# A change to a kernel

A Trainium2 kernel in Tile. Each change is traced through the code before it is run; then its result is given, and at the end why.

## The inputs

From the reference program:

~~~python
kernel_name = 'mk_recurrent_d1_jaxref_r2_0768df'
_drawn_inputs = setup_inputs
def setup_inputs(seed: int=0):
    np.random.seed(seed)
    _w = jnp.asarray
    def _L0_attn_setup():
        import jax, jax.numpy as jnp
        import numpy as np
        B, T, D, R = (8, 1024, 1024, 4)
        key = jax.random.key(seed)
        ks = jax.random.split(key, 9)
        u = jax.random.normal(ks[0], (B, T, D), dtype=jnp.float32)
        a = 3.0 + 0.2 * jax.random.uniform(ks[1], (D,), dtype=jnp.float32)
        b = 0.02 * jax.random.normal(ks[2], (D,), dtype=jnp.float32)
        c = 0.02 * jax.random.normal(ks[3], (D,), dtype=jnp.float32)
        d = 0.02 * jax.random.normal(ks[4], (D,), dtype=jnp.float32)
        gate_w = jax.random.normal(ks[5], (D, D), dtype=jnp.float32) / np.float32(np.sqrt(D))
        gate_b = jnp.zeros((D,), dtype=jnp.float32)
        d_lr_u = 0.02 * jax.random.normal(ks[6], (D, R), dtype=jnp.float32)
        d_lr_v = 0.02 * jax.random.normal(ks[7], (R, D), dtype=jnp.float32)
        return {'u': u, 'a': a, 'b': b, 'c': c, 'd': d, 'gate_w': gate_w, 'gate_b': gate_b, 'd_lr_u': d_lr_u, 'd_lr_v': d_lr_v}
    _L0_attn_in = _L0_attn_setup()
    def _L0_ffn_setup():
        import jax, jax.numpy as jnp
        import numpy as np
        TOP_K = 2
        key = jax.random.key(seed)
        ks = jax.random.split(key, 5)
        B, S, D, INTER, E = (4, 1024, 1024, 1024, 8)
        x = jax.random.normal(ks[0], (B, S, D), dtype=jnp.float32)
        w1 = jax.random.normal(ks[1], (INTER, D), dtype=jnp.float32) * (1.0 / np.sqrt(D))
        w3 = jax.random.normal(ks[2], (INTER, INTER), dtype=jnp.float32) * (1.0 / np.sqrt(INTER))
        w2 = jax.random.normal(ks[3], (D, INTER), dtype=jnp.float32) * (1.0 / np.sqrt(INTER))
        wr = jax.random.normal(ks[4], (E, D), dtype=jnp.float32) * (1.0 / np.sqrt(D))
        return {'x': x, 'w1': w1, 'w3': w3, 'w2': w2, 'wr': wr}
    _L0_ffn_in = _L0_ffn_setup()
    _d = {'L0_attn_u': _L0_attn_in['u'], 'L0_attn_a': _L0_attn_in['a'], 'L0_attn_b': _L0_attn_in['b'], 'L0_attn_c': _L0_attn_in['c'], 'L0_attn_d': _L0_attn_in['d'], 'L0_attn_gate_w': _L0_attn_in['gate_w'], 'L0_attn_gate_b': _L0_attn_in['gate_b'], 'L0_attn_d_lr_u': _L0_attn_in['d_lr_u'], 'L0_attn_d_lr_v': _L0_attn_in['d_lr_v'], 'L0_ffn_w1': _L0_ffn_in['w1'], 'L0_ffn_w3': _L0_ffn_in['w3'], 'L0_ffn_w2': _L0_ffn_in['w2'], 'L0_ffn_wr': _L0_ffn_in['wr']}
    _x0 = _d['L0_attn_u']
    _d['L0_attn_u'] = jax.random.normal(jax.random.fold_in(jax.random.key(seed), 1), (4, 1024, 1024), dtype=_x0.dtype)
    del _x0
    return _d
def setup_inputs(seed=0):
    import zlib
    import numpy as np
    out = dict(_drawn_inputs(seed))
    spreads = {'L0_attn_gate_b': (0.0, 0.8)}
    factors = {'L0_attn_a': 8.0,
     'L0_attn_b': 8.0,
     'L0_attn_c': 8.0,
     'L0_attn_gate_w': 4.385,
     'L0_attn_d_lr_u': 8.0,
     'L0_attn_d_lr_v': 8.0,
     'L0_ffn_w1': 7.842,
     'L0_ffn_w3': 2.955,
     'L0_ffn_wr': 8.0}
    for name, (base, spread) in spreads.items():
        noise = np.random.default_rng([zlib.crc32(name.encode()), seed]).standard_normal(out[name].shape)
        drawn = base * np.exp(spread * noise) if base else spread * noise
        out[name] = jnp.asarray(drawn.astype(out[name].dtype))
    for name, factor in factors.items():
        out[name] = (out[name] * factor).astype(out[name].dtype)
    return out
~~~

## The kernel

This version passes the check below.

~~~python
import heapq
from collections import deque
from contextlib import ExitStack
import concourse.bass as bass
import concourse.tile as tile
from concourse import mybir
from concourse.masks import make_identity
from concourse._compat import with_exitstack
F32 = mybir.dt.float32
I32 = mybir.dt.int32
U32 = mybir.dt.uint32
AF = mybir.ActivationFunctionType
ALU = mybir.AluOpType
AX = mybir.AxisListType
P = 128
Q = 256
SB = 4 * Q
@with_exitstack
def kernel_body(
    ctx: ExitStack,
    tc: tile.TileContext,
    x: bass.AP,
    xT: bass.AP,
    vecs: bass.AP,
    gw: bass.AP,
    lr_u: bass.AP,
    lr_v: bass.AP,
    w1: bass.AP,
    w3: bass.AP,
    w2: bass.AP,
    wr: bass.AP,
    out: bass.AP,
    T: int,
):
    NTOK, D = x.shape
    KD = D // P
    CG = wr.shape[2]
    E = 8
    R = lr_u.shape[2]
    NS = NTOK // SB
    H = 512
    NT = SB // P
    EPS = 1e-5
    HB = ((0, 0), (0, 1), (1, 0), (1, 1))
    class Pinned:
        def __init__(self, engine):
            self.engine = engine
        def __getattr__(self, name):
            f = getattr(self.engine, name)
            def call(*args, **kwargs):
                r = f(*args, **kwargs)
                tc.keep_in_program_order(r)
                return r
            return call
    nc = tc.nc
    pe, dve, act, pool, sync = (
        Pinned(e) for e in (nc.tensor, nc.vector, nc.scalar, nc.gpsimd, nc.sync)
    )
    const = ctx.enter_context(tc.tile_pool(name="const", bufs=1))
    sp = ctx.enter_context(tc.tile_pool(name="sp", bufs=1))
    cp = ctx.enter_context(tc.tile_pool(name="cp", bufs=2))
    dramp = ctx.enter_context(tc.tile_pool(name="dramp", bufs=1, space=bass.MemoryType.DRAM))
    ps_x = ctx.enter_context(tc.tile_pool(name="ps_x", bufs=2, space=bass.MemoryType.PSUM))
    ps_z = ctx.enter_context(tc.tile_pool(name="ps_z", bufs=2, space=bass.MemoryType.PSUM))
    ps_y = ctx.enter_context(tc.tile_pool(name="ps_y", bufs=1, space=bass.MemoryType.PSUM))
    ps_sm = ctx.enter_context(tc.tile_pool(name="ps_sm", bufs=1, space=bass.MemoryType.PSUM))
    ps_acc = ctx.enter_context(tc.tile_pool(name="ps_acc", bufs=1, space=bass.MemoryType.PSUM))
    class Held:
        def __init__(self, home, uses):
            self.home, self.uses = home, uses
            self.tile = home.popleft()
        def __getitem__(self, key):
            return self.tile[key]
        def drop(self):
            assert self.uses > 0
            self.uses -= 1
            if self.uses == 0:
                self.home.append(self.tile)
    NB, NQ = 21, 14
    blocks = deque(
        const.tile([P, 4, 2 * Q], F32, tag=f"b{i}", name=f"b{i}") for i in range(NB)
    )
    quarters = deque(
        const.tile([P, 2 * Q], F32, tag=f"q{i}", name=f"q{i}") for i in range(NQ)
    )
    def block(uses=1):
        return Held(blocks, uses)
    def quarter(uses=1):
        return Held(quarters, uses)
    ident = const.tile([P, P], F32, tag="ident", name="ident")
    make_identity(nc, ident)
    ones = const.tile([P, P], F32, tag="ones", name="ones")
    pool.memset(ones, 1.0)
    sel = const.tile([P, E], F32, tag="sel", name="sel")
    ids_i = const.tile([P, E], I32, tag="ids_i", name="ids_i")
    nc.gpsimd.iota(ids_i, pattern=[[1, E]], base=0, channel_multiplier=0)
    ids = const.tile([P, E], F32, tag="ids", name="ids")
    wr_sb = const.tile([P, KD, CG], F32, tag="wr", name="wr_sb")
    vec_sb = const.tile([P, 5, KD], F32, tag="vec", name="vec_sb")
    lru_sb = const.tile([P, KD, R], F32, tag="lru", name="lru_sb")
    usum = const.tile([P, KD, T // H], F32, tag="usum", name="usum")
    ug8 = const.tile([P, KD, E], F32, tag="ug8", name="ug8")
    y = const.tile([P, KD, E], F32, tag="y", name="y")
    acc = [ps_acc.tile([P, H], F32, tag=f"acc{n}", name=f"acc{n}") for n in range(2)]
    todo = []
    seq = [0]
    def at(place, f, *args):
        seq[0] += 1
        heapq.heappush(todo, (place, seq[0], f, args))
    def run_todo(place):
        while todo and todo[0][0] <= place:
            p, _, f, args = heapq.heappop(todo)
            g = f(*args)
            if hasattr(g, "__next__"):
                resume(p, g)
    def resume(p, g):
        step = next(g, None)
        if step is not None:
            at(p + step, resume, p + step, g)
    order = {"u": (1, 2, 5, 6, 7, 4, 3), "m": (1, 5, 6, 2, 7, 4, 3)}
    line = []
    for i in order["u"]:
        line += [("u", 0, i, i == 1), ("g", 0, i, i == 1)]
    line += [("m", 0, i, False) for i in order["m"]]
    for sb in range(1, NS):
        line += [("u", sb, i, False) for i in order["u"]]
        line += [("m", sb, i, False) for i in order["m"]]
    start = {}
    n = 0
    for kind, sb, i, plain in line:
        start[kind, sb, i] = n
        n += 8 if plain else 7
    END = n
    xn = {}
    gates = {}
    def load_xn(sb, I, J, uses):
        t = block(uses)
        sync.dma_start(t.tile, xT[sb, I, J])
        xn[sb, I, J] = t
    def scales(v, w):
        sd = sp.tile([P, w], F32, tag=f"sd{w}", name="sd")
        act.activation(sd, v, AF.Sqrt)
        r0 = sp.tile([P, w], F32, tag=f"r{w}", name="r0")
        dve.reciprocal(r0, sd)
        e = sp.tile([P, w], F32, tag=f"e{w}", name="e")
        dve.tensor_mul(e, r0, r0)
        dve.tensor_mul(e, e, v)
        dve.tensor_scalar(e, e, -0.5, 1.5, ALU.mult, ALU.add)
        return r0, e
    def part(t, a):
        return t[:, 2 * a : 2 * a + 2, :].rearrange("p b (k n) -> p (b k) n", n=Q)
    bc0 = {}
    def stats0(I, a, xb):
        mv = sp.tile([P, 2, 2], F32, tag="mv", name=f"mv_{I}{a}")
        for tt in range(2):
            xt = xb[:, 2 * tt : 2 * tt + 2, :]
            bn = sp.tile([P, 2, nc.vector.BN_STATS_DIM], F32, tag=f"bn{tt}", name=f"bn_{I}{a}{tt}")
            for n in range(2):
                dve.bn_stats(bn[:, n, :], xt[:, n, :])
            dve.bn_aggr(mv[:, tt, :], bn)
        xb.drop()
        v = sp.tile([P, 2], F32, tag="v2", name=f"v_{I}{a}")
        dve.tensor_scalar(v, mv[:, :, 1], EPS, None, ALU.add)
        dg = quarter()
        for tt in range(2):
            dve.tensor_scalar(
                dg[:, tt * P : (tt + 1) * P], ident, mv[:, tt, 0:1], None, ALU.mult
            )
        if I == 0:
            bc = acc[a].rearrange("p (s n) -> p s n", s=2)
        else:
            bc = ps_sm.tile([P, 2, Q], F32, tag="sm", name=f"bc_{I}{a}")
        pe.matmul(bc[:, 0, :], ones, dg[:, 0:Q], start=True, stop=True, skip_group_check=True)
        r0, e = scales(v, 2)
        dve.tensor_mul(e, e, r0)
        for tt in range(2):
            dve.tensor_scalar(
                dg[:, (2 + tt) * P : (3 + tt) * P], ident, e[:, tt : tt + 1], None, ALU.mult
            )
        pe.matmul(bc[:, 1, :], ones, dg[:, Q : 2 * Q], start=True, stop=True, skip_group_check=True)
        dg.drop()
        bc0[I, a] = bc
    def norm0(I, a, J):
        p = part(xn[0, I, J], a)
        bc = bc0[I, a]
        dve.tensor_tensor(p, p, bc[:, 0:1, :].to_broadcast([P, 4, Q]), ALU.subtract)
        dve.tensor_tensor(p, p, bc[:, 1:2, :].to_broadcast([P, 4, Q]), ALU.mult)
    def stats(sb, bcs):
        sums = sp.tile([P, NT], F32, tag="sums", name=f"sums_{sb}")
        sq = sp.tile([P, NT], F32, tag="sq", name=f"sq_{sb}")
        st = sp.tile([P, 2, NT], F32, tag="st", name=f"st_{sb}")
        xbs = []
        for n in range(NT // 2):
            xb = block()
            row = sb * SB + n * 2 * P
            sync.dma_start(
                xb.tile.rearrange("p (t h) d -> p t (h d)", t=2),
                x[row : row + 2 * P, :].rearrange("(t p) d -> p t d", p=P),
            )
            if n == 0:
                yield 4
            else:
                yield 1
            for tt in range(2):
                t = 2 * n + tt
                xt = xb[:, 2 * tt : 2 * tt + 2, :].rearrange("p h d -> p (h d)")
                act.activation(xt, xt, AF.Identity, accum_out=sums[:, t : t + 1])
                yield 0.5
                dve.tensor_scalar(
                    st[:, 0, t : t + 1], sums[:, t : t + 1], -1.0 / D, None, ALU.mult
                )
                yield 0.5
                act.activation(
                    xt, xt, AF.Square, bias=st[:, 0, t : t + 1], accum_out=sq[:, t : t + 1]
                )
                yield 1
            xb.drop()
        yield 1
        v = sp.tile([P, NT], F32, tag="v8", name=f"v_{sb}")
        dve.tensor_scalar(v, sq, 1.0 / D, EPS, ALU.mult, ALU.add)
        r0, e = scales(v, NT)
        yield 1
        dve.tensor_mul(st[:, 1, :], r0, e)
        ts = ps_sm.tile([2 * NT, P], F32, tag="sm", name=f"ts_{sb}")
        yield 1
        pe.transpose(ts, st.rearrange("p s t -> p (s t)"), ident)
        stT = sp.tile([2 * NT, P], F32, tag="stT", name=f"stT_{sb}")
        yield 1
        dve.tensor_copy(stT, ts)
        flat = dramp.tile([2 * NT, P], F32, tag=f"flat_{sb}", name=f"flat_{sb}")
        yield 0.5
        sync.dma_start(flat, stT)
        bc = block(16)
        sync.dma_start(
            bc.tile.rearrange("p (s h) n -> p s (h n)", s=2),
            flat.rearrange("(o s t) p -> o s (t p)", o=1, s=2).to_broadcast([P, 2, SB]),
        )
        bcs[sb] = bc
    def norm(sb, bcs):
        bc = bcs[sb]
        for I, J in HB:
            for a in range(2):
                p = part(xn[sb, I, J], a)
                m = bc[:, I : I + 1, a * Q : (a + 1) * Q].to_broadcast([P, 4, Q])
                r = bc[:, 2 + I : 3 + I, a * Q : (a + 1) * Q].to_broadcast([P, 4, Q])
                pool.tensor_tensor(p, p, m, ALU.add)
                bc.drop()
                yield 1.5
                dve.tensor_tensor(p, p, r, ALU.mult)
                bc.drop()
                yield 0.5
    def route(sb):
        plT = ps_sm.tile([P, Q], F32, tag="sm", name=f"plT_{sb}")
        for k in range(KD):
            J, b, kt = k // 4, k // 2 % 2, k % 2
            for g in range(4):
                I, a = g // 2, g % 2
                pe.matmul(
                    plT[g * CG : (g + 1) * CG, :],
                    wr_sb[:, k, :],
                    xn[sb, I, J][:, 2 * a + b, kt * Q : (kt + 1) * Q],
                    start=(k == 0),
                    stop=(k == KD - 1),
                )
            if k % 2:
                yield 1
        for IJ in HB:
            xn[(sb,) + IJ].drop()
        lgT = sp.tile([P, Q], F32, tag="lgT", name=f"lgT_{sb}")
        dve.tensor_copy(lgT, plT)
        yield 1
        pl = ps_sm.tile([P, 2, P], F32, tag="sm", name=f"pl_{sb}")
        for h in range(2):
            pe.transpose(pl[:, h, :], lgT[:, h * P : (h + 1) * P], ident)
        yield 1
        N8 = 8
        lg = sp.tile([P, N8, E], F32, tag="lg", name=f"lg_{sb}")
        for h in range(2):
            dve.tensor_copy(
                lg.rearrange("p (g h) e -> p g h e", h=2)[:, :, h, :],
                pl[:, h, :].rearrange("p (g e) -> p g e", e=CG)[:, :, 0:E],
            )
        mx = sp.tile([P, N8, 8], F32, tag="mx", name=f"mx_{sb}")
        ix = sp.tile([P, N8, 8], U32, tag="ix", name=f"ix_{sb}")
        for t in range(N8):
            dve.max(mx[:, t, :], lg[:, t, :])
            dve.max_index(ix[:, t, :], mx[:, t, :], lg[:, t, :])
            if t % 2:
                yield 1
        ixf = sp.tile([P, N8, 2], F32, tag="ixf", name=f"ixf_{sb}")
        dve.tensor_copy(ixf, ix[:, :, 0:2])
        df = sp.tile([P, N8], F32, tag="df", name=f"df_{sb}")
        dve.tensor_sub(df, mx[:, :, 0], mx[:, :, 1])
        yield 1
        g = sp.tile([P, 2, N8], F32, tag="g", name=f"g_{sb}")
        act.activation(g[:, 0, :], df, AF.Sigmoid)
        act.activation(g[:, 1, :], df, AF.Sigmoid, scale=-1.0)
        oh = sp.tile([P, 2, N8, E], F32, tag="oh", name=f"oh_{sb}")
        c = cp.tile([P, N8, CG], F32, tag="C", name=f"C_{sb}")
        pool.memset(c, 0.0)
        for j in range(2):
            dve.tensor_tensor(
                oh[:, j],
                ids.unsqueeze(1).to_broadcast([P, N8, E]),
                ixf[:, :, j : j + 1].to_broadcast([P, N8, E]),
                ALU.is_equal,
            )
            yield 1
            dve.tensor_mul(
                oh[:, j], oh[:, j], g[:, j, :].unsqueeze(2).to_broadcast([P, N8, E])
            )
            yield 1
        dve.tensor_add(c[:, :, 0:E], oh[:, 0], oh[:, 1])
        gates[sb] = c
    raw = {1: (0, 0), 2: (1, 0), 3: (1, 1)}
    weights = {"w1": w1, "gw": gw, "w3": w3}
    kept = {}
    op_t = {}
    op_ts = {}
    T_OF = ((1, 0, None), (3, None, 0), (3, 1, None), (2, None, 1))
    T_AT = (1, 2, 4, 6)
    def load_w(name, KN, uses):
        t = block(uses)
        sync.dma_start(t.tile, weights[name][KN])
        return t
    def t_sum(o, t, s, j):
        p, q, e = T_OF[j]
        pool.tensor_tensor(o.tile, t[:, p], t[:, q] if q is not None else s[e].tile, ALU.subtract)
    def keep_quarter(name, i, j, o):
        d = dramp.tile([P, 2 * Q], F32, tag=f"{name}_{i}_{j}", name=f"{name}_{i}_{j}")
        sync.dma_start(d, o.tile)
        kept[name, i, j] = d
        o.drop()
    def keep_block(name, i, t):
        d = dramp.tile([P, 4, 2 * Q], F32, tag=f"{name}_T{i}", name=f"{name}_T{i}")
        sync.dma_start(d, t.tile)
        kept[name, i] = d
        t.drop()
    def fresh_sums(kind, i, t, keep, lead):
        name = {"u": "w1", "g": "gw"}[kind]
        s = []
        place = start[kind, 0, i] - lead
        for j in range(4):
            o = quarter(1 + (j < 2) + keep)
            t_sum(o, t, s, j)
            s.append(o)
            if j in (1, 3):
                s[(j - 1) // 2 if j == 1 else 1].drop()
            op_ts[kind, 0, i, j] = o
            if keep:
                at(start[kind, 0, i] + 2 * T_AT[j], keep_quarter, name, i, j, o)
            if j < 3:
                yield (T_AT[j + 1] - T_AT[j]) * 2
        t.drop()
    def sub(eng, out, p, q, n=2):
        for h in range(0, 4, 4 // n):
            eng.tensor_tensor(
                out[:, h : h + 4 // n], p[:, h : h + 4 // n], q[:, h : h + 4 // n], ALU.subtract
            )
            yield 1
    def load_kept(kind, sb, i):
        name = {"u": "w1", "m": "w3"}[kind]
        t = block()
        sync.dma_start(t.tile, weights[name][raw[i]] if i in raw else kept[name, i])
        op_t[kind, sb, i] = t
    def load_kept_sum(kind, sb, i, j):
        o = quarter()
        sync.dma_start(o.tile, kept[{"u": "w1", "m": "w3"}[kind], i, j])
        op_ts[kind, sb, i, j] = o
    def first_weights(kind, name):
        keep = name == "w1"
        def S(i):
            return start[kind, 0, i]
        b = {}
        def load(key, KN, uses):
            b[key] = load_w(name, KN, uses)
        def one():
            op_t[kind, 0, 1] = b[1]
        def kept_sums_1():
            s = []
            for j in range(4):
                o = quarter(1 + (j < 2))
                t_sum(o, b[1], s, j)
                s.append(o)
                if j == 1:
                    s[0].drop()
                if j == 3:
                    s[1].drop()
                at(S(1) + 12 + 3 * j, keep_quarter, name, 1, j, o)
                yield 3
            b[1].drop()
        def two():
            op_t[kind, 0, 2] = b[2]
        def five():
            yield from sub(pool, b[5], b[5], b[1])
            b[1].drop()
            op_t[kind, 0, 5] = b[5]
            if keep:
                keep_block(name, 5, b[5])
        def six():
            yield from sub(dve, b[6], b[6], b[5])
            b[5].drop()
            op_t[kind, 0, 6] = b[6]
            if keep:
                keep_block(name, 6, b[6])
        def seven():
            yield from sub(pool, b[7], b[6], b[7])
            b[6].drop()
            op_t[kind, 0, 7] = b[7]
            if keep:
                keep_block(name, 7, b[7])
        def four():
            yield from sub(dve, b[4], b[4], b[6])
            b[6].drop()
            op_t[kind, 0, 4] = b[4]
            if keep:
                keep_block(name, 4, b[4])
        def three():
            op_t[kind, 0, 3] = b[3]
        off = 0 if kind == "u" else 1
        load(1, (0, 0), 2 + keep)
        one()
        if keep:
            at(S(1) + 2, kept_sums_1)
        at(-20 + off, lambda: load(2, (1, 0), 2))
        at(-19, two)
        at(-12 + off, lambda: load(5, (0, 1), 3 + keep))
        at(S(5) - 20, five)
        at(2 + off, lambda: load(6, (1, 1), 4 + keep))
        at(S(6) - 16, six)
        at(S(6) - 3 + off, lambda: load(7, (0, 0), 2 + keep))
        at(S(7) - 12, seven)
        at(S(6) + 3 + off, lambda: load(4, (1, 0), 2 + keep))
        at(S(7) - 4, four)
        at(S(3) - 14, lambda: load(3, (1, 1), 2))
        at(S(3) - 13, three)
        for i in order["u"][1:]:
            lead = 6
            at(S(i) + 2 - lead, lambda i=i: fresh_sums(kind, i, op_t[kind, 0, i], keep, lead))
    def prepare_w3(place, step):
        def sums(i, t):
            s = []
            for j in range(4):
                o = quarter(1 + (j < 2))
                t_sum(o, t, s, j)
                s.append(o)
                if j == 1:
                    s[0].drop()
                if j == 3:
                    s[1].drop()
                at(now[0] + 2, keep_quarter, "w3", i, j, o)
                now[0] += step
                yield step
            t.drop()
        def wait(p):
            now[0] += p
            return p
        def diff(out, p, q):
            for h in range(4):
                pool.tensor_tensor(out[:, h], p[:, h], q[:, h], ALU.subtract)
                yield wait(step)
        now = [place]
        b1 = load_w("w3", (0, 0), 2)
        t1 = load_w("w3", (0, 1), 3)
        yield wait(5)
        yield from sums(1, b1)
        yield from diff(t1, t1, b1)
        b1.drop()
        keep_block("w3", 5, t1)
        t2 = load_w("w3", (1, 1), 4)
        yield from sums(5, t1)
        yield from diff(t2, t2, t1)
        t1.drop()
        keep_block("w3", 6, t2)
        b2 = load_w("w3", (1, 0), 1)
        yield from sums(6, t2)
        t3 = load_w("w3", (0, 0), 2)
        yield from sums(2, b2)
        yield from diff(t3, t2, t3)
        t2.drop()
        keep_block("w3", 7, t3)
        t4 = load_w("w3", (1, 0), 2)
        yield from sums(7, t3)
        yield from diff(t4, t4, t2)
        t2.drop()
        keep_block("w3", 4, t4)
        b3 = load_w("w3", (1, 1), 1)
        yield from sums(4, t4)
        yield from sums(3, b3)
    S_OF = {
        1: (0, 0),
        2: (0, 1),
        4: (1, 1),
        5: "s1",
        6: "s2",
        3: "s4",
        7: "s3",
    }
    left = {}
    left_q = {}
    A_AT = (1, 2, 4, 5)
    def s1(kind, sb, n):
        a21, a22 = left[kind, sb, (1, 0)], left[kind, sb, (1, 1)]
        o = block(1 + n)
        for q in (3, 0, 1, 2):
            dve.tensor_tensor(o[:, q], a21[:, q], a22[:, q], ALU.add)
            if q == 0:
                yield 0.5
        a21.drop()
        a22.drop()
        left[kind, sb, "s1"] = o
    def s2(kind, sb, n):
        p, a11 = left[kind, sb, "s1"], left[kind, sb, (0, 0)]
        o = block(2 * n)
        for q in (2, 3, 0, 1):
            dve.tensor_tensor(o[:, q], p[:, q], a11[:, q], ALU.subtract)
            if q == 3:
                yield 0.5
        p.drop()
        a11.drop()
        left[kind, sb, "s2"] = o
    def s4(kind, sb, n):
        o, a12 = left[kind, sb, "s2"], left[kind, sb, (0, 1)]
        for h in (2, 0):
            dve.tensor_tensor(
                o[:, h : h + 2], a12[:, h : h + 2], o[:, h : h + 2], ALU.subtract
            )
            yield 1
        a12.drop()
        left[kind, sb, "s4"] = o
    def s3(kind, sb, n):
        a11, a21 = left[kind, sb, (0, 0)], left[kind, sb, (1, 0)]
        o = block(n)
        for h in (2, 0):
            dve.tensor_tensor(
                o[:, h : h + 2], a11[:, h : h + 2], a21[:, h : h + 2], ALU.subtract
            )
            yield 1
        a11.drop()
        a21.drop()
        left[kind, sb, "s3"] = o
    def left_sums(kind, sb, i, n):
        a = left[kind, sb, S_OF[i]]
        s = []
        for j in range(4):
            o = quarter(n + (1, 1, 0, 0)[j])
            if j == 0:
                pool.tensor_tensor(o.tile, a[:, 2], a[:, 3], ALU.add)
            elif j == 1:
                pool.tensor_tensor(o.tile, s[0].tile, a[:, 0], ALU.subtract)
                s[0].drop()
            elif j == 2:
                pool.tensor_tensor(o.tile, a[:, 0], a[:, 2], ALU.subtract)
            else:
                pool.tensor_tensor(o.tile, a[:, 1], s[1].tile, ALU.subtract)
                s[1].drop()
            s.append(o)
            left_q[kind, sb, i, j] = o
            if j < 3:
                yield 2 * (A_AT[j + 1] - A_AT[j])
    def small(ps, A, B, start, stop, rows_first):
        for mt in range(2):
            for kt in range(2):
                w, m = (A, B) if rows_first else (B, A)
                pe.matmul(
                    ps[:, mt * Q : (mt + 1) * Q],
                    w[:, kt * Q + mt * P : kt * Q + (mt + 1) * P],
                    m[:, kt * Q : (kt + 1) * Q],
                    start=(start and mt == 0 and kt == 0),
                    stop=(stop and mt == 1 and kt == 1),
                    skip_group_check=True,
                )
    tiles = {}
    class Half:
        def __init__(self, kind, sb, i, plain):
            self.kind, self.sb, self.i, self.plain = kind, sb, i, plain
            self.tag = f"{kind}{sb}_{i}"
            self.rows_first = kind == "m"
        def begin(self):
            kind, sb, i = self.kind, self.sb, self.i
            src = kind if kind != "g" else "u"
            self.A = left[src, sb, S_OF[i]]
            self.src = src
            self.t = op_t[kind, sb, i]
            self.X = ps_x.tile([P, 2 * Q], F32, tag="X", name=f"X_{self.tag}")
            self.Z = ps_z.tile([P, 2 * Q], F32, tag="Z", name=f"Z_{self.tag}")
            self.prev, self.dst = targets(kind, sb, i)
        def first(self, q, ps):
            if self.prev is None:
                act.copy(self.dst[:, q], ps)
            else:
                dve.tensor_add(self.dst[:, q], ps, self.prev[:, q])
            if self.plain:
                self.whole(q)
        def more(self, q, ps):
            dve.tensor_add(self.dst[:, q], ps, self.dst[:, q])
            self.whole(q)
        def whole(self, q):
            whole(self.kind, self.sb, self.i, q)
        def step(self, n):
            if n == 0:
                self.begin()
            A, t = self.A, self.t
            ts = [op_ts.get((self.kind, self.sb, self.i, j)) for j in range(4)]
            s = [left_q.get((self.src, self.sb, self.i, j)) for j in range(4)]
            def go(ps, a, b, start, stop):
                small(ps, a, b, start, stop, self.rows_first)
            if self.plain:
                q = n // 2
                ps = self.X if q % 2 == 0 else self.Z
                go(ps, A[:, q // 2 * 2 + n % 2], t[:, n % 2 * 2 + q % 2], n % 2 == 0, n % 2 == 1)
                if n % 2:
                    self.first(q, ps)
            elif n == 0:
                go(self.X, A[:, 0], t[:, 0], True, False)
                self.first(0, self.X)
            elif n == 1:
                go(self.Z, s[0].tile, ts[0].tile, True, False)
                self.first(3, self.Z)
                s[0].drop()
                ts[0].drop()
            elif n == 2:
                go(self.X, s[1].tile, ts[1].tile, False, False)
                self.first(1, self.X)
                s[1].drop()
                ts[1].drop()
            elif n == 3:
                Y = ps_y.tile([P, 2 * Q], F32, tag="Y", name=f"Y_{self.tag}")
                go(Y, A[:, 1], t[:, 2], True, True)
                self.more(0, Y)
            elif n == 4:
                go(self.X, s[2].tile, ts[2].tile, False, False)
                self.more(3, self.X)
                s[2].drop()
                ts[2].drop()
            elif n == 5:
                go(self.Z, s[3].tile, t[:, 3], False, True)
                self.more(1, self.Z)
                s[3].drop()
            elif n == 6:
                go(self.X, A[:, 3], ts[3].tile, False, True)
                self.first(2, self.X)
                self.whole(2)
                ts[3].drop()
            if n == (7 if self.plain else 6):
                self.A.drop()
                t.drop()
    def targets(kind, sb, i):
        T = tiles
        k = (kind, sb)
        uses = {"u": {"c11": 3, "c12": 2, "c21": 2, "c22": 2}}.get(kind, {})
        def new(name):
            T[k + (name,)] = block(uses.get(name, 1))
            return T[k + (name,)]
        early2 = order["u" if kind == "g" else kind].index(2) < order[
            "u" if kind == "g" else kind
        ].index(6)
        if i == 1:
            return None, new("c21" if early2 else "c11")
        if i == 5:
            return None, new("c22")
        if i == 2:
            if early2:
                return T[k + ("c21",)], new("c11")
            return T[k + ("c11",)], T[k + ("c11",)]
        if i == 6:
            c12 = new("c12")
            if early2:
                return T[k + ("c21",)], T[k + ("c21",)]
            return T[k + ("c11",)], new("c21")
        if i == 3:
            return T[k + ("c12",)], T[k + ("c12",)]
        return T[k + ("c21",)], T[k + ("c21",)]
    def whole(kind, sb, i, q):
        k = (kind, sb)
        if i == 6:
            c12, c21, c22 = (tiles[k + (n,)] for n in ("c12", "c21", "c22"))
            dve.tensor_add(c12[:, q], c22[:, q], c21[:, q])
        elif i == 7:
            c21, c22 = (tiles[k + (n,)] for n in ("c21", "c22"))
            dve.tensor_add(c22[:, q], c22[:, q], c21[:, q])
            done(kind, sb, 1, 1, q, c22)
        elif i == 2:
            done(kind, sb, 0, 0, q, tiles[k + ("c11",)])
        elif i == 4:
            done(kind, sb, 1, 0, q, tiles[k + ("c21",)])
        elif i == 3:
            done(kind, sb, 0, 1, q, tiles[k + ("c12",)])
    here = [0]
    def done(kind, sb, I, J, q, c):
        if kind == "u":
            act.activation(c[:, q], c[:, q], AF.Silu)
            if q == 2:
                left["m", sb, (I, J)] = c
        elif kind == "m":
            act.activation(c[:, q], c[:, q], AF.Silu)
            if q == 2:
                at(here[0] + 3, scatter, sb, I, J, c)
        elif q == 2:
            at(here[0] + 1, gated, sb, I, J, c)
    def scatter(sb, I, J, c):
        for a in range(2):
            for mt in range(2):
                g = a * 2 + mt
                pe.matmul(
                    acc[J][g * CG : (g + 1) * CG, :],
                    gates[sb][:, I * 4 + g, :],
                    c[:, 2 * a : 2 * a + 2, mt * Q : (mt + 1) * Q],
                    start=(sb, I, J) in scattered_first,
                    stop=(sb, I, J) in scattered_last,
                )
        c.drop()
    scattered_first = ((0, 0, 0), (0, 1, 1))
    scattered_last = ((NS - 1, 1, 0), (NS - 1, 0, 1))
    def gated(sb, I, J, c):
        xb = xn[sb, I, J]
        for b in range(2):
            for mt in range(2):
                m = J * 4 + b * 2 + mt
                def piece(t):
                    return t.tile.rearrange("p (a b) (m n) -> p a b m n", b=2, n=Q)[:, :, b, mt, :]
                act.activation(piece(c), piece(c), AF.Sigmoid, bias=vec_sb[:, 4, m : m + 1])
                yield 1
                dve.scalar_tensor_tensor(
                    piece(c),
                    piece(c),
                    1.0,
                    piece(xb),
                    ALU.mult,
                    ALU.mult,
                    accum_out=usum[:, m, sb * 2 + I : sb * 2 + I + 1],
                )
                if sb == 0 and I == 0:
                    dve.tensor_copy(ug8[:, m, :], piece(c)[:, 0, 0:E])
                yield 0.5
        xb.drop()
        c.drop()
    def recurrence():
        av, bv, cv, dv = (vec_sb[:, i, :] for i in range(4))
        lrv = block()
        lrv_sb = lrv.tile.rearrange("p a n -> p (a n)")[0:R, 0:D]
        sync.dma_start(lrv_sb, lr_v)
        um = const.tile([P, KD], F32, tag="um", name="um")
        dve.tensor_reduce(um, usum, AX.X, ALU.add)
        dve.tensor_scalar(um, um, 1.0 / T, None, ALU.mult)
        yield 2
        pr = ps_sm.tile([R, 1], F32, tag="sm", name="pr")
        for k in range(KD):
            pe.matmul(pr, lru_sb[:, k, :], um[:, k : k + 1], start=(k == 0), stop=(k == KD - 1))
        yield 2
        rk = const.tile([R, 1], F32, tag="rk", name="rk")
        dve.tensor_copy(rk, pr)
        yield 2
        pd = ps_sm.tile([P, KD], F32, tag="sm", name="pd")
        for m in range(KD):
            pe.matmul(pd[:, m : m + 1], lrv_sb[:, m * P : (m + 1) * P], rk, start=True, stop=True)
        lrv.drop()
        yield 2
        deff = const.tile([P, KD], F32, tag="deff", name="deff")
        dve.scalar_tensor_tensor(deff, pd, 1.0 / max(1.0, float(R)), dv, ALU.mult, ALU.add)
        aa = const.tile([P, KD], F32, tag="aa", name="aa")
        act.activation(aa, av, AF.Tanh)
        yield 1
        first = const.tile([P, KD], F32, tag="first", name="first")
        dve.tensor_scalar(first, aa, 1e-6, None, ALU.max)
        dve.reciprocal(first, first)
        dve.tensor_mul(first, first, aa)
        def along(v):
            return v.unsqueeze(2).to_broadcast([P, KD, E])
        yield 1
        bu = const.tile([P, KD, E], F32, tag="bu", name="bu")
        dve.tensor_mul(bu, ug8, along(bv))
        dve.tensor_mul(bu[:, :, 0], bu[:, :, 0], first)
        yield 1
        aab = const.tile([P, KD, E], F32, tag="aab", name="aab")
        dve.tensor_copy(aab, along(aa))
        s = const.tile([P, KD, E], F32, tag="s", name="s")
        for k in range(KD):
            if k % 2 == 0:
                yield 1
            dve.tensor_tensor_scan(s[:, k, :], aab[:, k, :], bu[:, k, :], 0.0, ALU.mult, ALU.add)
        yield 1
        dve.tensor_mul(s, s, along(cv))
        yield 1
        dve.tensor_mul(y, ug8, along(deff))
        yield 1
        dve.tensor_add(y, y, s)
    x0 = {}
    def load_x0(I, a):
        xb = block()
        row = I * H + a * 2 * P
        sync.dma_start(
            xb.tile.rearrange("p (t h) d -> p t (h d)", t=2),
            x[row : row + 2 * P, :].rearrange("(t p) d -> p t d", p=P),
        )
        x0[I, a] = xb
    def consts():
        sync.dma_start(wr_sb, wr)
        sync.dma_start(vec_sb, vecs)
        sync.dma_start(lru_sb, lr_u)
        dve.tensor_reduce(
            sel, ident.rearrange("p (g e) -> p e g", e=CG)[:, 0:E, :], AX.X, ALU.add
        )
        dve.tensor_copy(ids, ids_i)
    def copy_rows(n):
        lo = max(n * 2 * P, E)
        sync.dma_start(out[lo : (n + 1) * 2 * P, :], x[lo : (n + 1) * 2 * P, :])
    USES = {(0, 0): 4, (0, 1): 3, (1, 0): 3, (1, 1): 3}
    G = {(0, 0): 2, (0, 1): 2, (1, 0): 1, (1, 1): 2}
    load_x0(0, 0)
    load_x0(0, 1)
    load_xn(0, 0, 0, USES[0, 0] + G[0, 0])
    first_weights("u", "w1")
    first_weights("g", "gw")
    at(-25, load_xn, 0, 0, 1, USES[0, 1] + G[0, 1])
    at(-18, load_x0, 1, 0)
    at(-17, load_x0, 1, 1)
    at(-16, load_xn, 0, 1, 0, USES[1, 0] + G[1, 0])
    at(-15, load_xn, 0, 1, 1, USES[1, 1] + G[1, 1])
    at(-10, lambda: stats0(0, 0, x0[0, 0]))
    at(-9, norm0, 0, 0, 0)
    at(-8, lambda: stats0(0, 1, x0[0, 1]))
    at(-7, norm0, 0, 1, 0)
    at(1, norm0, 0, 0, 1)
    at(3, norm0, 0, 1, 1)
    at(5, lambda: stats0(1, 0, x0[1, 0]))
    at(8, norm0, 1, 0, 0)
    at(10, norm0, 1, 0, 1)
    at(12, lambda: stats0(1, 1, x0[1, 1]))
    at(15, norm0, 1, 1, 0)
    at(17, norm0, 1, 1, 1)
    at(18, consts)
    for IJ in HB:
        at(0, lambda IJ=IJ: left.__setitem__(("u", 0, IJ), xn[(0,) + IJ]))
    halves = []
    for kind, sb, i, plain in line:
        h = Half(kind, sb, i, plain)
        halves.append(h)
        S = start[kind, sb, i]
        n = 2 if sb == 0 and kind == "u" else 1
        if kind != "g" and not plain:
            at(S + 2 - 8, left_sums, kind, sb, i, n)
        if kind == "m" or (kind == "u" and sb > 0):
            at(S - 10, load_kept, kind, sb, i)
            for j in range(4):
                at(S + 2 * T_AT[j] - 9, load_kept_sum, kind, sb, i, j)
    for sb in range(NS):
        n = 2 if sb == 0 else 1
        U = {i: start["u", sb, i] for i in range(1, 8)}
        at(U[5] - 12, s1, "u", sb, n)
        at(U[5] - 9, s2, "u", sb, n)
        at(U[7] - 10, s3, "u", sb, n)
        at(U[3] - 8.6, s4, "u", sb, n)
        at(U[5] - 4, route, sb)
        M = {i: start["m", sb, i] for i in range(1, 8)}
        at(M[5] - 8, s1, "m", sb, 1)
        at(M[5] - 4, s2, "m", sb, 1)
        at(M[7] - 12, s3, "m", sb, 1)
        at(M[3] - 12, s4, "m", sb, 1)
        for r in range(4):
            at(M[1] + 10 * r, copy_rows, 4 * sb + r)
        if sb + 1 < NS:
            bcs = {}
            at(M[1] + 1, stats, sb + 1, bcs)
            for k, (I, J) in enumerate(HB):
                at(M[1] + 16 + 3 * k, load_xn, sb + 1, I, J, USES[I, J])
            at(M[1] + 30, norm, sb + 1, bcs)
            for IJ in HB:
                at(
                    M[1] + 29,
                    lambda sb=sb, IJ=IJ: left.__setitem__(
                        ("u", sb + 1, IJ), xn[(sb + 1,) + IJ]
                    ),
                )
    at(start["m", 0, 1] + 12, recurrence)
    at(start["u", 0, 7] + 2, lambda: prepare_w3(start["u", 0, 7] + 2, 1.5))
    w2_sb = {}
    def load_w2(n, h):
        t = block()
        sync.dma_start(t.tile, w2[n, :, 4 * h : 4 * h + 4, :])
        w2_sb[n, h] = t
    for n in range(2):
        for h in range(2):
            at(END - 20 + 2 * n + h, load_w2, n, h)
    steps = sorted(
        (start[kind, sb, i] + 2 * n, k, n)
        for k, (kind, sb, i, plain) in enumerate(line)
        for n in range(8 if plain else 7)
    )
    for place, k, n in steps:
        here[0] = place
        run_todo(place)
        halves[k].step(n)
    end = block()
    y8 = end.tile.rearrange("p a n -> p (a n)")[0:E, 0:D]
    x8 = end.tile.rearrange("p a n -> p (a n)")[0:E, D : 2 * D]
    nc.sync.dma_start(x8, x[0:E, :])
    for q in range(KD // 4):
        ty = ps_sm.tile([E, 4, P], F32, tag="sm", name=f"ty_{q}")
        for j in range(4):
            nc.tensor.transpose(ty[:, j, :], y[:, 4 * q + j, :], ident)
        nc.vector.tensor_copy(y8[:, q * 4 * P : (q + 1) * 4 * P], ty.rearrange("e j p -> e (j p)"))
    run_todo(10**9)
    last = block()
    accs = last.tile.rearrange("p a n -> p (a n)")[:, 0:D]
    ppS = last.tile.rearrange("p a n -> p (a n)")[:, D : 2 * D]
    o8 = block().tile.rearrange("p a n -> p (a n)")[0:E, 0:D]
    nc.scalar.copy(accs[:, 0:H], acc[0])
    nc.vector.tensor_copy(accs[:, H : 2 * H], acc[1])
    accT = const.tile([P, KD, CG], F32, tag="accT", name="accT")
    nc.gpsimd.memset(accT, 0.0)
    ta = ps_x.tile([P, KD, E], F32, tag="X", name="ta")
    for k in range(KD):
        nc.tensor.matmul(ta[:, k, :], accs[:, k * P : (k + 1) * P], sel, start=True, stop=True)
    nc.vector.tensor_copy(accT[:, :, 0:E], ta)
    pp = [ps_z.tile([P, H], F32, tag="Z", name=f"pp{n}") for n in range(2)]
    for n in range(2):
        for k in range(2):
            for g in range(4):
                kk = 2 * g + k
                nc.tensor.matmul(
                    pp[n][g * CG : (g + 1) * CG, :],
                    accT[:, kk, :],
                    w2_sb[n, kk // 4][:, kk % 4, :],
                    start=(k == 0),
                    stop=(k == 1),
                )
    for n in range(2):
        cols = slice(n * H, (n + 1) * H)
        nc.vector.tensor_copy(ppS[:, cols], pp[n])
        ps = ps_x.tile([E, H], F32, tag="X", name=f"p2_{n}")
        nc.tensor.matmul(ps, sel, ppS[:, cols], start=True, stop=True)
        nc.scalar.activation(o8[:, cols], ps, AF.Silu)
        nc.vector.tensor_mul(o8[:, cols], o8[:, cols], y8[:, cols])
        nc.vector.tensor_add(o8[:, cols], o8[:, cols], x8[:, cols])
        nc.sync.dma_start(out[0:E, cols], o8[:, cols])
def kernel(
    L0_attn_u,
    L0_attn_a,
    L0_attn_b,
    L0_attn_c,
    L0_attn_d,
    L0_attn_gate_w,
    L0_attn_gate_b,
    L0_attn_d_lr_u,
    L0_attn_d_lr_v,
    L0_ffn_w1,
    L0_ffn_w3,
    L0_ffn_w2,
    L0_ffn_wr,
):
    import numpy as np
    import concourse.bacc as bacc
    from concourse.bass_utils import run_bass_kernel_spmd
    B, T, D = L0_attn_u.shape
    KD = D // P
    def contraction_first(w, cols):
        w = np.asarray(w)
        n = w.shape[0] // cols
        return np.ascontiguousarray(w.reshape(n, cols, w.shape[1] // P, P).transpose(0, 3, 2, 1))
    def blocks(w):
        w = np.asarray(w).reshape(2, 2, Q, 2, 2, 2, P)
        return np.ascontiguousarray(w.transpose(3, 0, 6, 4, 1, 5, 2)).reshape(2, 2, P, 4, 2 * Q)
    def token_blocks(x):
        x = np.asarray(x).reshape(-1, 2, 2, Q, 2, 2, 2, P)
        return np.ascontiguousarray(x.transpose(0, 1, 4, 7, 2, 5, 6, 3)).reshape(
            -1, 2, 2, P, 4, 2 * Q
        )
    vecs = [L0_attn_a, L0_attn_b, L0_attn_c, L0_attn_d, L0_attn_gate_b]
    R = L0_attn_d_lr_u.shape[1]
    arrays = {
        "x": np.ascontiguousarray(np.asarray(L0_attn_u).reshape(B * T, D)),
        "xT": token_blocks(L0_attn_u),
        "vecs": np.ascontiguousarray(
            np.stack([np.asarray(v).reshape(KD, P) for v in vecs]).transpose(2, 0, 1)
        ),
        "gw": blocks(L0_attn_gate_w),
        "lr_u": np.ascontiguousarray(
            np.asarray(L0_attn_d_lr_u).reshape(KD, P, R).transpose(1, 0, 2)
        ),
        "lr_v": np.ascontiguousarray(np.asarray(L0_attn_d_lr_v)),
        "w1": blocks(L0_ffn_w1),
        "w3": blocks(L0_ffn_w3),
        "w2": contraction_first(L0_ffn_w2, 512),
        "wr": np.pad(
            contraction_first(L0_ffn_wr, L0_ffn_wr.shape[0])[0], ((0, 0), (0, 0), (0, 24))
        ),
    }
    nc = bacc.Bacc("TRN2", target_bir_lowering=False, num_devices=1)
    args = {
        n: nc.dram_tensor(f"in_{n}", a.shape, mybir.dt.from_np(a.dtype), kind="ExternalInput").ap()
        for n, a in arrays.items()
    }
    out = nc.dram_tensor("out", (B * T, D), F32, kind="ExternalOutput").ap()
    with tile.TileContext(nc) as tc:
        kernel_body(tc, **args, out=out, T=T)
    r = run_bass_kernel_spmd(nc, [{f"in_{n}": a for n, a in arrays.items()}], core_ids=[0])
    return r.results[0]["out"].reshape(B, T, D)
~~~

## The check

Each version is built for the chip and then run in the instruction-level simulator with its race detector on. The run must end, and the outputs must be finite and agree with the reference within bounds. A version can fail by a data race, a semaphore race, a deadlock, NaN or inf, wrong values, a read of memory that it has not written, or a refusal by the build. The simulator fills memory that was never written with NaN and refuses most reads of bytes that still belong to an earlier tile. Tile gives a tile its slot at its first write; tiles of one tag take their slots in the order in which the code first writes them, while other ready work may be reordered; a deadlock over slots is found when the kernel is built.

## Change 1, to the kernel above

~~~diff
--- before.py
+++ after.py
@@ -150,7 +150,7 @@
     def part(t, a):
         return t[:, 2 * a : 2 * a + 2, :].rearrange("p b (k n) -> p (b k) n", n=Q)
     bc0 = {}
-    def stats0(I, a, xb):
+    def stats0(I, a, xb, lag):
         mv = sp.tile([P, 2, 2], F32, tag="mv", name=f"mv_{I}{a}")
         for tt in range(2):
             xt = xb[:, 2 * tt : 2 * tt + 2, :]
@@ -170,14 +170,22 @@
             bc = acc[a].rearrange("p (s n) -> p s n", s=2)
         else:
             bc = ps_sm.tile([P, 2, Q], F32, tag="sm", name=f"bc_{I}{a}")
-        pe.matmul(bc[:, 0, :], ones, dg[:, 0:Q], start=True, stop=True, skip_group_check=True)
         r0, e = scales(v, 2)
         dve.tensor_mul(e, e, r0)
         for tt in range(2):
             dve.tensor_scalar(
                 dg[:, (2 + tt) * P : (3 + tt) * P], ident, e[:, tt : tt + 1], None, ALU.mult
             )
-        pe.matmul(bc[:, 1, :], ones, dg[:, Q : 2 * Q], start=True, stop=True, skip_group_check=True)
+        yield lag
+        for s in range(2):
+            pe.matmul(
+                bc[:, s, :],
+                ones,
+                dg[:, s * Q : (s + 1) * Q],
+                start=True,
+                stop=True,
+                skip_group_check=True,
+            )
         dg.drop()
         bc0[I, a] = bc
     def norm0(I, a, J):
@@ -189,7 +197,6 @@
         sums = sp.tile([P, NT], F32, tag="sums", name=f"sums_{sb}")
         sq = sp.tile([P, NT], F32, tag="sq", name=f"sq_{sb}")
         st = sp.tile([P, 2, NT], F32, tag="st", name=f"st_{sb}")
-        xbs = []
         for n in range(NT // 2):
             xb = block()
             row = sb * SB + n * 2 * P
@@ -197,32 +204,15 @@
                 xb.tile.rearrange("p (t h) d -> p t (h d)", t=2),
                 x[row : row + 2 * P, :].rearrange("(t p) d -> p t d", p=P),
             )
-            if n == 0:
-                yield 4
-            else:
-                yield 1
-            for tt in range(2):
-                t = 2 * n + tt
-                xt = xb[:, 2 * tt : 2 * tt + 2, :].rearrange("p h d -> p (h d)")
-                act.activation(xt, xt, AF.Identity, accum_out=sums[:, t : t + 1])
-                yield 0.5
-                dve.tensor_scalar(
-                    st[:, 0, t : t + 1], sums[:, t : t + 1], -1.0 / D, None, ALU.mult
-                )
-                yield 0.5
-                act.activation(
-                    xt, xt, AF.Square, bias=st[:, 0, t : t + 1], accum_out=sq[:, t : t + 1]
-                )
-                yield 1
-            xb.drop()
-        yield 1
+            at(here[0] + 6, squares, xb, 2 * n, sums, sq, st)
+            yield 5
+        yield 9
         v = sp.tile([P, NT], F32, tag="v8", name=f"v_{sb}")
         dve.tensor_scalar(v, sq, 1.0 / D, EPS, ALU.mult, ALU.add)
         r0, e = scales(v, NT)
-        yield 1
         dve.tensor_mul(st[:, 1, :], r0, e)
         ts = ps_sm.tile([2 * NT, P], F32, tag="sm", name=f"ts_{sb}")
-        yield 1
+        yield 5
         pe.transpose(ts, st.rearrange("p s t -> p (s t)"), ident)
         stT = sp.tile([2 * NT, P], F32, tag="stT", name=f"stT_{sb}")
         yield 1
@@ -236,6 +226,26 @@
             flat.rearrange("(o s t) p -> o s (t p)", o=1, s=2).to_broadcast([P, 2, SB]),
         )
         bcs[sb] = bc
+    def squares(xb, t0, sums, sq, st):
+        xt = [xb[:, 2 * t : 2 * t + 2, :].rearrange("p h d -> p (h d)") for t in range(2)]
+        for t in range(2):
+            act.activation(xt[t], xt[t], AF.Identity, accum_out=sums[:, t0 + t : t0 + t + 1])
+            yield 1
+        yield 2
+        dve.tensor_scalar(
+            st[:, 0, t0 : t0 + 2], sums[:, t0 : t0 + 2], -1.0 / D, None, ALU.mult
+        )
+        yield 1
+        for t in range(2):
+            act.activation(
+                xt[t],
+                xt[t],
+                AF.Square,
+                bias=st[:, 0, t0 + t : t0 + t + 1],
+                accum_out=sq[:, t0 + t : t0 + t + 1],
+            )
+            yield 1
+        xb.drop()
     def norm(sb, bcs):
         bc = bcs[sb]
         for I, J in HB:
@@ -245,10 +255,11 @@
                 r = bc[:, 2 + I : 3 + I, a * Q : (a + 1) * Q].to_broadcast([P, 4, Q])
                 pool.tensor_tensor(p, p, m, ALU.add)
                 bc.drop()
-                yield 1.5
-                dve.tensor_tensor(p, p, r, ALU.mult)
-                bc.drop()
-                yield 0.5
+                at(here[0] + 4, scale, p, r, bc)
+                yield 2
+    def scale(p, r, bc):
+        dve.tensor_tensor(p, p, r, ALU.mult)
+        bc.drop()
     def route(sb):
         plT = ps_sm.tile([P, Q], F32, tag="sm", name=f"plT_{sb}")
         for k in range(KD):
@@ -695,7 +706,7 @@
         elif kind == "m":
             act.activation(c[:, q], c[:, q], AF.Silu)
             if q == 2:
-                at(here[0] + 3, scatter, sb, I, J, c)
+                at(here[0] + 6, scatter, sb, I, J, c)
         elif q == 2:
             at(here[0] + 1, gated, sb, I, J, c)
     def scatter(sb, I, J, c):
@@ -720,7 +731,7 @@
                 def piece(t):
                     return t.tile.rearrange("p (a b) (m n) -> p a b m n", b=2, n=Q)[:, :, b, mt, :]
                 act.activation(piece(c), piece(c), AF.Sigmoid, bias=vec_sb[:, 4, m : m + 1])
-                yield 1
+                yield 2
                 dve.scalar_tensor_tensor(
                     piece(c),
                     piece(c),
@@ -743,19 +754,19 @@
         um = const.tile([P, KD], F32, tag="um", name="um")
         dve.tensor_reduce(um, usum, AX.X, ALU.add)
         dve.tensor_scalar(um, um, 1.0 / T, None, ALU.mult)
-        yield 2
+        yield 4
         pr = ps_sm.tile([R, 1], F32, tag="sm", name="pr")
         for k in range(KD):
             pe.matmul(pr, lru_sb[:, k, :], um[:, k : k + 1], start=(k == 0), stop=(k == KD - 1))
-        yield 2
+        yield 3
         rk = const.tile([R, 1], F32, tag="rk", name="rk")
         dve.tensor_copy(rk, pr)
-        yield 2
+        yield 4
         pd = ps_sm.tile([P, KD], F32, tag="sm", name="pd")
         for m in range(KD):
             pe.matmul(pd[:, m : m + 1], lrv_sb[:, m * P : (m + 1) * P], rk, start=True, stop=True)
         lrv.drop()
-        yield 2
+        yield 3
         deff = const.tile([P, KD], F32, tag="deff", name="deff")
         dve.scalar_tensor_tensor(deff, pd, 1.0 / max(1.0, float(R)), dv, ALU.mult, ALU.add)
         aa = const.tile([P, KD], F32, tag="aa", name="aa")
@@ -817,17 +828,17 @@
     at(-17, load_x0, 1, 1)
     at(-16, load_xn, 0, 1, 0, USES[1, 0] + G[1, 0])
     at(-15, load_xn, 0, 1, 1, USES[1, 1] + G[1, 1])
-    at(-10, lambda: stats0(0, 0, x0[0, 0]))
+    at(-10, lambda: stats0(0, 0, x0[0, 0], 0))
     at(-9, norm0, 0, 0, 0)
-    at(-8, lambda: stats0(0, 1, x0[0, 1]))
+    at(-8, lambda: stats0(0, 1, x0[0, 1], 0))
     at(-7, norm0, 0, 1, 0)
     at(1, norm0, 0, 0, 1)
     at(3, norm0, 0, 1, 1)
-    at(5, lambda: stats0(1, 0, x0[1, 0]))
-    at(8, norm0, 1, 0, 0)
+    at(4, lambda: stats0(1, 0, x0[1, 0], 4))
+    at(8.5, norm0, 1, 0, 0)
     at(10, norm0, 1, 0, 1)
-    at(12, lambda: stats0(1, 1, x0[1, 1]))
-    at(15, norm0, 1, 1, 0)
+    at(11, lambda: stats0(1, 1, x0[1, 1], 4))
+    at(15.5, norm0, 1, 1, 0)
     at(17, norm0, 1, 1, 1)
     at(18, consts)
     for IJ in HB:
@@ -861,10 +872,10 @@
             at(M[1] + 10 * r, copy_rows, 4 * sb + r)
         if sb + 1 < NS:
             bcs = {}
-            at(M[1] + 1, stats, sb + 1, bcs)
+            at(M[1] - (9 if sb == 0 else 14), stats, sb + 1, bcs)
             for k, (I, J) in enumerate(HB):
-                at(M[1] + 16 + 3 * k, load_xn, sb + 1, I, J, USES[I, J])
-            at(M[1] + 30, norm, sb + 1, bcs)
+                at(M[1] + 18 + 3 * k, load_xn, sb + 1, I, J, USES[I, J])
+            at(M[1] + 28, norm, sb + 1, bcs)
             for IJ in HB:
                 at(
                     M[1] + 29,
~~~

### Trace

1. The hunks in order.
- `stats0`: gains `lag`; both `ones` matmuls (bank `acc[a]` or tag `sm`) move after `yield lag`; quarter `dg` is held longer.
- `stats`: the per-tile work moves to `squares`, scheduled at `here[0] + 6`; yields become 5 per `n`, then 9, then 5 before `pe.transpose(ts, ...)` (tag `sm`).
- `norm`: the multiply moves to `scale` at `here[0] + 4`; block `bc` keeps 16 uses.
- `done`: scatter goes from +3 to +6. `gated`: yield 2 in place of 1.
- `recurrence`: yields 2,2,2,2 become 4,3,4,3 around `pr`, `rk`, `pd`, `deff` (tag `sm`).
- Schedule: `stats0` at 4 and 11 with lag 4; `norm0` at 8.5 and 15.5; `stats` at M1-9 or M1-14; `load_xn` at M1+18; `norm` at M1+28.

2. `stats0`. For I=0 the lag is 0: `resume` pushes place -10 again, which pops before -9, so `bc0[0, 0]` exists for `norm0`. For I=1, a=0: first part at 4, matmuls at 8, `norm0` at 8.5 and 10. For a=1: first part at 11, matmuls at 15, `norm0` at 15.5 and 17. `route` takes `sm` at U5-4 = 30-4 = 26 and `s1` reads blocks (1,0),(1,1) at 18, both later. `dg` is filled in both halves before the yield and dropped after the matmuls. The order closes it.

3. `squares`. Is every column of `sq` written before `v` reads it? With M = start of m half 1 and sb=0, `stats` runs n=0..3 at M-9, M-4, M+1, M+6; it resumes at M+11 and then at M+20. `squares` for n=0 starts at M-3, for n=3 at M+12. Within one, the Identity passes are at +0 and +1, the DVE scaling at +4, the Square passes at +5 and +6, the drop at +7. The last Square is at M+18, and `v` reads `sq` at M+20. `st[:, 0]` for n=3 is written at M+16. Closed.

4. `norm` and `scale`. Eight adds and eight scales drop `bc` sixteen times, matching `block(16)`. `bcs[sb]` is set when `stats` ends: transpose M+25, copy M+26, DMA at M+26.5, which pops before `norm` at M+28. For sb=1 (start M-14) everything is five places earlier. The last `load_xn` is at M+27, before the first add. In `norm` the add for pair k is at M+28+2k and its multiply four places later; M+42 is the last add and M+46 the last multiply. The next half's s sums start after the remaining m halves: m has 7x7=49 places, so u half 1 of the next sb starts at M+49. Its `left_sums` start at M+43 and read block (0,0), scaled at M+32 and M+34. Closed.

5. Tag `sm`, one slot (`ps_sm`, `bufs=1`). Who holds it around M+16 to M+28 in sb=0? `recurrence` starts at M+12. `yield 4` gives `pr` matmuls at M+16. `yield 3` gives the `rk` copy, the last reader of `pr`, at M+19. `yield 4` gives `pd` matmuls at M+23. `yield 3` gives `deff`, the reader of `pd`, at M+26. From step 3, `ts` is created at M+20 but is first written at M+20+5 = M+25, by `pe.transpose`. The first writes are therefore `pr` 16, `pd` 23, `ts` 25, while the last read of `pd` is at 26.

6. Does that only delay the transpose, or close a cycle? All these calls go through `Pinned`, whose `tc.keep_in_program_order(r)` fixes their order. The slot of `ts` frees only when `pd` is released, which needs `deff` on VectorE. At M+26 `deff` (pushed at M+23) has a lower sequence number than the `stT` copy (pushed at M+25), so those two alone are in a harmless order. The half steps between them must be traced.

7. Place M+25. Halves m1, m5, m6, m2 start at M, M+7, M+14, M+21. The one with a step at M+25 is i=2, n=2: `go(self.X, s[1].tile, ts[1].tile, ...)` and then `self.first(1, self.X)`. For i=2 in "m", `early2` is false, since index 3 is not below 2, so `prev` is `c11` and `first` issues `dve.tensor_add`. `run_todo(place)` runs before `halves[k].step(n)`, so on TensorE the transpose precedes this matmul, and on VectorE this add precedes `deff` of M+26. The chain: `transpose(ts)` waits for `deff`; `deff` is behind the M+25 add; the add waits for the M+25 matmul; the matmul is behind the transpose. `tc.keep_in_program_order(r)` fixes the order on VectorE and on TensorE, so neither queue can pass the blocked entry. A cycle.

8. Was it open before? Old `recurrence` read `pd` at M+20, and old `stats` (M+1, with 4+4, then 1+4 three times, then 1, 1, 1) transposed at M+27. The uses were disjoint; the new yields overlap them.

9. Remaining places. The `gated` shift moves the last accumulations later; each piece's multiply still follows its Sigmoid. `scatter` at +6 keeps its order on TensorE and holds block `c` three places longer. `stats` now keeps up to three blocks live out of `NB` = 21, beside w3 preparation, the u and g outputs and operands. A rough count near M-9 gives around 17 to 20, and an empty deque would stop the build earlier; this is not fully summed and stays a lesser possibility.

10. Weighing. The cycle at M+23 to M+26 follows from fixed places on every schedule and should be found when slots are assigned at build. Block exhaustion is only possible. The forecast is a deadlock over the single `sm` slot between `pd` and `ts`.

Verdict before the run: it deadlocks (chance of passing: 4 in 100).

### Result

The version deadlocked.

~~~text
DeadlockException: Deadlock detected!
Tile ts_1_1416 (needed by I-1476, InstMatmult from kernel.py::51) is waiting for a slot of tag 'sm' of pool 'ps_sm' (bufs=1); all of that tag's slots are held by pd_1448.
If the tiles on a line above must be live at the same time, raise bufs= for their tag or give some of them another tag.
  line 1006, in kernel: with tile.TileContext(nc) as tc:
~~~

## Trying a fix

Steps 5 to 7 found it: `ts_1_1416` is `ts` of `stats`, I-1476 its transpose at M+25, and `pd_1448` the holder of `sm`. Beyond them, `gated`'s `yield 2` moves its last `usum` write to M+15.5, after `um` reads at M+12. A start at M+16 cures both.

~~~diff
--- before.py
+++ after.py
@@ -884,5 +884,5 @@
                     ),
                 )
-    at(start["m", 0, 1] + 12, recurrence)
+    at(start["m", 0, 1] + 16, recurrence)
     at(start["u", 0, 7] + 2, lambda: prepare_w3(start["u", 0, 7] + 2, 1.5))
     w2_sb = {}
~~~

`pr` now holds `sm` from M+20 to M+23, `ts` from M+25 to M+26 and `pd` from M+27 to M+30, each read before the next write. `um` follows the last `usum` write at M+15.5. Block `lrv` is live from M+16 to M+27; a count gives at most about 20 of `NB` = 21 there, and 18 near M+27. The remaining risk is an uncounted block or another fault behind the deadlock. Chance of passing: 88 in 100.

The patched version passed the check.

The run confirms that M+16 clears the deadlock and hides no third fault for the check; the patched version was not run on a chip. It does not test the `usum` hazard alone, since the failing build stopped first. The patch cures both: slot uses become disjoint, and the last `usum` write at M+15.5 precedes the read. It gives up four places of earlier start for `recurrence`, with `lrv` held correspondingly later.

## Why change 1 failed

One slot with pinned order decides it: a first write waits for the previous tile's last read, so that read must not stand in program order behind anything that needs the write. `bufs=1`, `Pinned` and the message support this; the path through the add at M+25 is likely, since no line of the message names it. Before the change, `deff` at M+20 came ahead of the transpose at M+27.

The second fault follows another rule: a read waits only for writes that stand before it in program order, so `um` has to follow every `usum` write. The old yields of `gated` ended at M+11.5, before the read at M+12.

On a chip. The build stops while the instructions are being ordered, so no program exists and nothing reaches a chip.

On a chip. The build stops while the instructions are being ordered, so no program exists and nothing reaches a chip.

The trace in hindsight. Steps 5 to 7 decided it, and their places recount correctly. Step 4: "everything is five places earlier" is false for sb=1: `norm` and `load_xn` stay at M+28 and M+18 onward; only `stats` moves. Its clause that the next half's sums "start after the remaining m halves" is also false: they start at M+43, and the last `m` half has steps from M+42 to M+54. Neither error touches the verdict.

Step 9 missed a second fault. The last g half starts at M-7, so `gated` starts at M+6 and writes its `usum` columns at M+8, M+10.5, M+13 and M+15.5. At M+12 two of those were still unwritten. No run showed this fault, because the build stopped first; the patched version lacks it.

The block exhaustion that step 9 left open did not occur: the patched version keeps that block schedule near M-9 and builds.

To carry over. When yields or start places move in a pinned schedule, list for each tag whose slots are reused the places of every first write and last read across all generators that share it. Do the same for the last write and first read of each buffer handed from one generator to another, as `usum` is.
